# A change to a kernel

A Trainium2 kernel in raw Bass. Each change is traced through the code before it is run; then its result is given, and at the end why.

## The inputs

From the reference program:

~~~python
kernel_name = 'mk_perceiver_d1_seqx_r2_9c17eb'
~~~

The reference program's inputs, by name, type and shape:

~~~text
x: float32 [4, 128, 512]
ctx_1024: float32 [4, 2048, 512]
fside_1x1xSxS2_0: float32 [1, 1, 128, 2048]
L0_xattn_Wq: float32 [512, 512]
L0_xattn_Wk: float32 [512, 512]
L0_xattn_Wv: float32 [512, 512]
L0_xattn_Wo: float32 [512, 512]
L0_attn_lower_bound: float32 [512]
L0_attn_attn_norm_w: float32 [512]
L0_attn_w_i: float32 [512, 512]
L0_attn_w_f: float32 [512, 512]
L0_attn_w_g: float32 [512, 512]
L0_attn_g_norm_w: float32 [512]
L0_attn_w_o: float32 [512, 512]
L0_attn_mlp_norm_w: float32 [512]
L0_attn_w_gate: float32 [2816, 512]
L0_attn_w_down: float32 [512, 1408]
L0_ffn_Wr: float32 [512, 8]
L0_ffn_br: float32 [8]
L0_ffn_W1: float32 [8, 512, 2048]
L0_ffn_b1: float32 [8, 2048]
L0_ffn_W2: float32 [8, 2048, 512]
L0_ffn_b2: float32 [8, 512]
~~~

## The kernel

This version passes the check below. Parts that the changes do not touch are left out, as marked.

~~~python
from contextlib import ExitStack
import concourse.bass as bass
from concourse import mybir
F32 = mybir.dt.float32
F32R = mybir.dt.float32r
BF16 = mybir.dt.bfloat16
I32 = mybir.dt.int32
U32 = mybir.dt.uint32
ALU = mybir.AluOpType
ACT = mybir.ActivationFunctionType
AX = mybir.AxisListType
P = 128
B = 4
D = 512
DT = D // P
KEYS = 2048
HEADS = 16
DH = D // HEADS
# ... lines 19 to 26 left out
BANK = 512
# ... lines 28 to 52 left out
TERNARY = [(mat, k, 2, 0, D) for mat in MATS[0:4] for k in range(0, DT, 2)]
# ... lines 54 to 72 left out
        at = held.index(one)
# ... lines 74 to 83 left out
    def at(self, *key):
        return self.sem, self.value[key]
    def made(self, *key):
        assert self.keys[self.turn] == key, (self.keys[self.turn], key)
        self.turn += 1
        return self.sem, self.by
class Steps:
    def __init__(self, sem):
        self.sem, self.count = sem, 0
    def made(self):
        self.count += 1
        return self.sem, 1
    def last(self):
        return self.sem, self.count
class Ring:
    def __init__(self, banks, first=0):
        self.banks, self.turn, self.of = banks, first, {}
        self.freed = {w: None for w in banks}
    def take(self, use, freed):
        w = self.banks[self.turn % len(self.banks)]
        self.turn += 1
        return w, self.hold(w, use, freed)
# ... lines 106 to 108 left out
        before, self.freed[w], self.of[use] = self.freed[w], freed, w
        return before
def perceiver_block(nc, a, out):
    with ExitStack() as life:
# ... lines 113 to 116 left out
        def events(name, keys, by=1):
            return Events(sem(name), list(keys), by)
        psum = life.enter_context(nc.psum_tensor("psum", [P, 8, BANK], F32))
# ... lines 120 to 123 left out
        x1 = sb("x1", [P, B, D], F32)
# ... lines 125 to 131 left out
        tok = sb("tok", [P, 4, B], F32)
        lower = sb("lower", [P, 2, DT], F32)
# ... lines 134 to 188 left out
        LAST_TURN = turns[-1]
        tensor_own, vector_own, scalar_own, gpsimd_own = (
            Steps(sem(name)) for name in ("tensor_own", "vector_own", "scalar_own", "gpsimd_own"))
# ... lines 192 to 262 left out
        def piece_place(u):
            mat, k, k_count, lo, count = TERNARY[u % len(TERNARY)]
# ... lines 265 to 274 left out
        def tensor_attention(pe):
# ... lines 276 to 392 left out
            def multiply_quad(n):
# ... lines 394 to 397 left out
                pe.wait_ge(*least_made.at(min(BLOCKS * n + BLOCKS, LAST_TURN)))
# ... lines 399 to 453 left out
        def vector_attention(dve):
# ... lines 455 to 461 left out
            def normalise_x():
# ... lines 463 to 468 left out
                for t in range(B):
                    dve.wait_ge(*row_rooted.at(0, t))
                    dve.tensor_scalar(x_in[:, t, :], x_in[:, t, :], meanvar[:, t, 0:1], rstd[:, t:t + 1],
                                      ALU.subtract, ALU.mult).then_inc(*row_normed.made(0, t))
# ... lines 473 to 489 left out
            def add_bias(s, j):
# ... lines 491 to 495 left out
                dve.tensor_tensor_reduce(
                    places_of(s)[:, j, :], psum[:, j, :], biasmap[:, (s % BLOCKS) * BANK:(s % BLOCKS + 1) * BANK], 1.0,
                    HIGHEST, ALU.add, ALU.min, top[:, s % 2, j:j + 1]).then_inc(*biased.made(s, j))
# ... lines 499 to 505 left out
            def mask_top(s):
                dve.wait_ge(*biased.at(s, QUAD - 1))
                dve.tensor_tensor(masked[:, s % 2, :, :],
                                  top[:, s % 2, :].rearrange("p (o j) -> p o j", o=1).broadcast_to([P, RANGES, QUAD]),
                                  own_range.rearrange("p (a o) -> p a o", o=1).broadcast_to([P, RANGES, QUAD]),
                                  ALU.mult).then_inc(*top_masked.made(s))
            def join_ranges(s):
                dve.wait_ge(*top_spread.at(s))
                dve.tensor_reduce(shift[:, s % 2, :], top_out.rearrange("p a j -> p j a"), AX.X,
                                  ALU.min).then_inc(*least_made.made(s))
# ... lines 516 to 518 left out
            def finish(n):
# ... lines 520 to 523 left out
                dve.tensor_tensor(oT[:, :] if n < QUADS - 1 else last, quad_out, inverse[:, :],
                                  ALU.mult).then_inc(*weighted.made(n))
# ... lines 526 to 529 left out
            def find_means():
                dve.wait_ge(*sums_joined.at("all"))
                first = 0
                for mats in (MATS[0:4], MATS[4:5], MATS[5:6]):
                    those = slice(MATS.index(mats[0]), MATS.index(mats[-1]) + 1)
                    count = sum(piece[0] in mats for piece in TERNARY)
                    dve.tensor_reduce(wmean[:, 0, those],
                                      mean_out[:, first:first + count].rearrange("p (m s) -> p m s", m=len(mats)),
                                      AX.X, ALU.add).then_inc(*own.made())
                    dve.wait_ge(*own.last())
                    dve.tensor_scalar(wmean[:, 0, those], wmean[:, 0, those], 1.0 / (P * COLS[mats[0]]), 1e-5,
                                      ALU.mult, ALU.max).then_inc(*own.made())
# ... lines 542 to 545 left out
            def scale_weights(p):
# ... lines 547 to 549 left out
                dve.tensor_scalar(place, place, wmean[:, 1, mat:mat + 1], ROUND_MAGIC, ALU.mult,
                                  ALU.add).then_inc(*scaled.made(p))
# ... lines 552 to 554 left out
            def add_attention(b):
# ... lines 556 to 558 left out
                dve.tensor_tensor(x_kept[:, b, :], psum[:, wo_at[b], :], x_kept[:, b, :],
                                  ALU.add).then_inc(*x1_added.made(b))
# ... lines 561 to 600 left out
        def scalar_attention(act):
# ... lines 602 to 611 left out
            def copy_values(h, c, pair):
# ... lines 613 to 616 left out
                act.copy(keys_and_values[:, h % 2, 1, kb * HALF:(kb + 2) * HALF],
                         psum[:, work.of["values", h, c, pair], :]).then_inc(*values_copied.made(h, c, pair))
# ... lines 619 to 624 left out
            def copy_rows():
                for t in range(B):
                    act.wait_ge(*x_turned.at(t))
                    act.copy(xh_hi[:, :, t * P:(t + 1) * P],
                             psum[:, scores.of["x", t], :].rearrange("p (k t) -> p k t", k=DT)).then_inc(
                                 *x_copied.made(t))
            def turn_bias():
                act.wait_ge(*bias_in.at("all"))
                act.activation(bias_ranges[:, :, :].rearrange("p a (k r) -> p a k r", k=KTILES),
                               biasmap[:, :].rearrange("p (k a r) -> p a k r", k=KTILES, a=RANGES), ACT.Copy,
                               scale=-1.0).then_inc(*bias_turned.made("all"))
            def scale_queries():
                for g in range(DT):
                    act.wait_ge(*q_projected.at(g))
                    act.activation(q_all[:, g, :], psum[:, g, :], ACT.Copy,
                                   scale=-float(DH) ** -0.5).then_inc(*q_scaled.made(g))
# ... lines 641 to 648 left out
            def make_ternary(p):
                mat, k, k_count, lo, count = TERNARY[p]
# ... lines 651 to 653 left out
                act.activation(ternary_piece[:, 0:k_count * count], piece_place(len(TERNARY) + p), ACT.Identity,
                               bias=magic[:, 1:2], scale=1.0).then_inc(*made_ternary.made(p))
# ... lines 656 to 686 left out
        def gpsimd_attention(pool):
# ... lines 688 to 702 left out
            for t in range(B):
                pool.wait_ge(*row_measured.at(0, t))
                pool.tensor_scalar(rstd[:, t:t + 1], meanvar[:, t, 1:2], 1.0, 1e-5, ALU.mult,
                                   ALU.add).then_inc(*own.made())
# ... lines 707 to 720 left out
        def sync_attention(sp):
# ... lines 722 to 733 left out
            def load_piece(u):
                p = u % len(TERNARY)
                mat, k, k_count, lo, count = TERNARY[p]
# ... lines 737 to 740 left out
                sp.dma_start(piece_place(u).rearrange("p (k n) -> p k n", k=k_count),
                             rows(a[f"w_{mat}_t"])[:, k:k + k_count, lo:lo + count]).then_inc(*raw_in[u % 2].made(u))
            def store_piece(p):
                mat, k, k_count, lo, count = TERNARY[p]
# ... lines 745 to 749 left out
            def load_early():
# ... lines 751 to 755 left out
                sp.dma_start(x_kept[:, :, :], a["x"].rearrange("b s d -> s b d")).then_inc(*x_loaded.made("again"))
# ... lines 757 to 759 left out
                sp.dma_start(lower[:, 0, :], a["lower"]).then_inc(*lower_in.made("all"))
# ... lines 761 to 805 left out
        x_kept = sb("x_kept", [P, B, D], F32, region_2)
# ... lines 807 to 811 left out
        scan = sb("scan", [P, 2, B, D], F32, region_2)
# ... lines 813 to 815 left out
        up = sb("up", [P, BANK], F32, region_2)
# ... lines 817 to 826 left out
        b2_stack = sb("b2_stack", [STACKED, D], F32R, region_2)
# ... lines 828 to 835 left out
        before = sb("before", [P, P], BF16, region_2)
# ... lines 837 to 839 left out
        best = sb("best", [P, B, 8], F32, region_2)
        best_at = sb("best_at", [P, B, 8], U32, region_2)
        region_2.close()
# ... lines 843 to 849 stand in the diff
        Z_BY_VECTOR = 1
        ROW = D + 4
        PIECES = 8
        PLACES, HIGHS = 13, DT
# ... lines 854 to 863 left out
        tokens = range(B)
# ... lines 865 to 869 left out
        SQUARED = (("a", 0), ("a", 1), ("a", 2), ("state", 0), ("a", 3), ("o", 0), ("state", 1), ("o", 1),
                   ("residual", 0), ("m", 0), ("state", 2), ("o", 2), ("residual", 1), ("m", 1), ("state", 3), ("o", 3),
                   ("residual", 2), ("z", 0), ("m", 2), ("residual", 3), ("z", 1), ("m", 3), ("z", 2), ("z", 3))
# ... lines 873 to 880 left out
        WHOLE_COPIED = (("a", 0), ("a", 1), ("a", 2), ("o", 0), ("a", 3), ("o", 1), ("m", 0), ("o", 2), ("m", 1),
                        ("o", 3), ("m", 2), ("m", 3))
        Z_TURNED = ((0, 0), (0, 1), (0, 2), (1, 0), (1, 1), (1, 2), (2, 0), (2, 1), (2, 2), (3, 0), (3, 1), (3, 2))
# ... lines 884 to 890 stand in the diff
        quantum_ready, factored, rounded = (events(name, order) for name, order in (
            ("quantum_ready", QUANTA), ("factored", FACTORED), ("rounded", ROUNDED)))
        spread_ready, row_turned, row_copied = (events(name, tokens) for name in
                                                ("spread_ready", "row_turned", "row_copied"))
        whole_turned, whole_copied = events("whole_turned", WHOLE_TURNED), events("whole_copied", WHOLE_COPIED)
        z_turned = events("z_turned", Z_TURNED)
        z_copied_v = events("z_copied_v", [(b, Z_BY_VECTOR) for b in tokens])
# ... lines 898 to 911 stand in the diff
            "x2_turned", "x2_copied", "logits_done", "logits_ready"))
        eight = Ring(tuple(range(8)))
        last = QUADS - 1
        def z_copied(b, k):
            return (z_copied_v if k == Z_BY_VECTOR else z_copied_a).at(b, k)
        def z_bank(b, k):
            return psum[:, eight.of["z", b, k], 0:len(z_tiles[k]) * P].rearrange("p (k t) -> p k t", t=P)
# ... lines 919 to 924 left out
        def tensor_recurrence(pe, score, rest_of_turn, multiply_quad, fold_sums, add_attention, add_attention_early):
            def take(use, *freed):
                if use[0] in ("row", "a") and use[1] < EARLY_BATCHES:
                    w, free = work.take(use, freed[0])
                    pe.wait_ge(*free)
                    return w
                w, free = eight.take(use, freed)
                if free is None:
                    ring = scores if w in scores.banks else work
                    free = (ring.freed[w] if w in ring.banks else weighted.at(last),)
                for one in free:
                    pe.wait_ge(*one)
                return w
# ... lines 938 to 940 left out
            def turn_whole(key, b):
                w = take((key, b), whole_copied.at(key, b))
# ... lines 943 to 947 left out
            def turn_quantum(b):
                pe.wait_ge(*spread_ready.at(b))
                w = take(("row", b), row_copied.at(b))
                pe.transpose(psum[:, w, 0:P], spread[:, b, :], ident[:, :]).then_inc(*row_turned.made(b))
            def project(mat, b):
                if (mat, b) == ("f", 0):
                    pe.wait_ge(*ternary_in.at("recurrence"))
                w = take((mat, b), fi_scaled.at(mat, b))
# ... lines 956 to 962 left out
            def project_gate(b):
                w = take(("g", b), g_swished.at(b))
# ... lines 965 to 970 left out
            def turn_state(b):
                w = take(("state", b), gated_rows.at(b))
# ... lines 973 to 977 left out
            def multiply_output(b):
                w = take(("o_product", b), o_added.at(b))
# ... lines 980 to 985 left out
            def multiply_up(b, i):
                lo, count = GROUPS[i]
                if (b, i) == (0, 0):
                    pe.wait_ge(*wq_in.at("gate"))
# ... lines 990 to 996 stand in the diff
                                       tern["gate"][:, k, base + lo:base + lo + count], start=(k == 0),
                                       stop=(k == DT - 1))
                mm.then_inc(*up_done.made(b, i))
            def turn_z(b, k):
                if k == 0:
                    pe.wait_ge(*rounded.at("z", b))
                w = take(("z", b, k), z_copied(b, k))
# ... lines 1004 to 1006 left out
            def multiply_down(b):
                if b == 0:
                    pe.wait_ge(*wv_in.at("down"))
                w = take(("down", b), x2_added.at(b))
# ... lines 1011 to 1016 left out
            def turn_x2(b):
                w = take(("x", b), x2_copied.at(b))
# ... lines 1019 to 1023 left out
            def route(b):
                if b == 0:
                    pe.wait_ge(*route_in.at("b2", GATE_AT[-1]))
                w = take(("logits", b), logits_ready.at(b))
# ... lines 1028 to 1047 left out
            score(LAST_TURN)
            turn_whole("a", 1)
            rest_of_turn(LAST_TURN)
# ... lines 1051 to 1060 left out
            add_attention(B - 1, take(("wo", B - 1), x1_added.at(B - 1)))
# ... lines 1062 to 1121 left out
        def vector_recurrence(dve, begin_turn, join_ranges, transpose_turn, invert_sums, finish, add_attention):
            own = vector_own
            def prepare():
                dve.wait_ge(*lower_in.at("all"))
                dve.wait_ge(*small_in.at("mlp_norm"))
                dve.tensor_scalar(lower[:, 1, :], lower[:, 0, :], -0.5, 0.5, ALU.mult, ALU.add).then_inc(*own.made())
                dve.wait_ge(*own.last())
                dve.tensor_scalar(lower[:, 0, :], lower[:, 0, :], 0.5, 0.5, ALU.mult, ALU.add)
                dve.tensor_scalar(wmean[:, 0, :], wmean[:, 0, :], 1.0 / 127.0, None,
                                  ALU.mult).then_inc(*centred.made("prepared"))
                dve.wait_ge(*centred.at("prepared"))
            def measure_x1(b):
                dve.wait_ge(*x1_added.at(b))
                dve.bn_stats(stats[:, b, :], x_kept[:, b, :]).then_inc(*own.made())
                dve.wait_ge(*own.last())
                dve.bn_aggr(meanvar[:, b, :], stats[:, b, :]).then_inc(*row_measured.made(1, b))
            def centre(b):
                dve.wait_ge(*row_measured.at(1, b))
                dve.scalar_tensor_tensor(rows_f[:, b, :], x_kept[:, b, :], meanvar[:, b, 0:1], gains[:, 0, :],
                                         ALU.subtract, ALU.mult).then_inc(*centred.made(b))
# ... lines 1142 to 1145 left out
            def factor(key, b):
                one = slice(b, b + 1)
                quantum, scaling, root = (scalars(key + part)[:, one] for part in ("_quantum", "_factor", "_rn"))
# ... lines 1149 to 1151 left out
                dve.tensor_scalar(scaling, scaling, root, 127.0, ALU.mult, ALU.mult).then_inc(*factored.made(key, b))
            def scale(mat, b):
# ... lines 1154 to 1157 left out
                dve.scalar_tensor_tensor(
                    scan[:, at, b, :].rearrange("p (c t) -> p c t", c=DT),
                    psum[:, eight.of[mat, b], :].rearrange("p (c t) -> p c t", c=DT), wmean[:, 0, i:i + 1],
# ... lines 1161 to 1167 stand in the diff
                dve.wait_ge(*own.last())
                for c in range(DT):
                    span = slice(c * P, (c + 1) * P)
                    scanning = dve.tensor_tensor_scan(state[:, b, span], scan[:, 1, b, span], scan[:, 0, b, span],
                                                      0.0, ALU.mult, ALU.add)
                scanning.then_inc(*scanned.made(b))
            def gate_state(b):
                dve.wait_ge(*squared.at("state", b))
                dve.wait_ge(*g_gained.at(b))
                dve.tensor_tensor(rows_f[:, b, :], psum[:, eight.of["state", b], :], gate_rows[:, b, :],
                                  ALU.mult).then_inc(*gated_rows.made(b))
            def add_output(b):
                dve.wait_ge(*residual.at(b))
                dve.wait_ge(*o_done.at(b))
                dve.scalar_tensor_tensor(x1[:, b, :], psum[:, eight.of["o_product", b], :], tok[:, 1, b:b + 1],
                                         x1[:, b, :], ALU.mult, ALU.add).then_inc(*o_added.made(b))
            def gate_up(b, i):
                lo, count = GROUPS[i]
                part = z[:, b, lo:lo + count]
                dve.wait_ge(*up_swished.at(b, i))
# ... lines 1188 to 1199 stand in the diff
                dve.scalar_tensor_tensor(x1[:, b, :], psum[:, eight.of["down", b], :], tok[:, 3, b:b + 1],
                                         x1[:, b, :], ALU.mult, ALU.add).then_inc(*x2_added.made(b))
            def measure_x2(b):
                dve.wait_ge(*x2_added.at(b))
                dve.bn_stats(stats[:, b, :], x1[:, b, :]).then_inc(*own.made())
                dve.wait_ge(*own.last())
                dve.bn_aggr(meanvar[:, b, :], stats[:, b, :]).then_inc(*row_measured.made(2, b))
            def normalise_x2(b):
                dve.wait_ge(*row_rooted.at(2, b))
                dve.tensor_scalar(xm[:, b, 0:D], x1[:, b, :], meanvar[:, b, 0:1], scalars("rstd2")[:, b:b + 1],
                                  ALU.subtract, ALU.mult).then_inc(*row_normed.made(2, b))
            def best_of(b):
                dve.wait_ge(*logits_done.at(b))
                dve.tensor_tensor(logits[:, b, :], psum[:, eight.of["logits", b], 0:EXPERTS], br[:, :],
                                  ALU.add).then_inc(*logits_ready.made(b))
# ... lines 1215 to 1222 left out
            join_ranges(EARLY_TURN)
# ... lines 1224 to 1230 left out
            join_ranges(EARLY_TURN + 1)
# ... lines 1232 to 1236 left out
            join_ranges(EARLY_TURN + 2)
# ... lines 1238 to 1241 left out
            peak("a", 2, centred.at(2))
            begin_turn(EARLY_TURN + 3)
            transpose_turn(EARLY_TURN + 2)
# ... lines 1245 to 1252 stand in the diff
            scale("f", 1)
            invert_sums(last)
            finish(last)
            recur(0)
            scale("i", 1)
# ... lines 1258 to 1263 left out
            scale("f", 2)
            factor("o", 0)
            scale("i", 2)
# ... lines 1267 to 1273 left out
            scale("f", 3)
            peak("m", 0, mlp_gained.at(0))
            scale("i", 3)
# ... lines 1277 to 1282 left out
            peak("m", 1, mlp_gained.at(1))
            gate_up(0, 0)
            factor("m", 1)
# ... lines 1286 to 1291 stand in the diff
            peak("m", 2, mlp_gained.at(2))
# ... lines 1293 to 1320 stand in the diff
            measure_x2(2)
            copy_z(3)
            normalise_x2(2)
# ... lines 1324 to 1329 left out
        def scalar_recurrence(act, turn):
            def square(key, b, ready, src, column):
                act.wait_ge(*ready)
                if squared.turn:
                    act.wait_ge(squared.sem, squared.turn)
                act.activation(junk[:, 0:src.shape[-1]], src, ACT.Square,
                               accum_out=scalars(column)[:, b:b + 1]).then_inc(*squared.made(key, b))
            def square_centred(b):
                square("a", b, centred.at(b), rows_f[:, b, :], "a_rn")
            def square_state(b):
                square("state", b, state_turned.at(b), psum[:, eight.of["state", b], :], "state")
            def square_gated(b):
                square("o", b, gated_rows.at(b), rows_f[:, b, :], "o_rn")
            def square_residual(b):
                square("residual", b, o_added.at(b), x1[:, b, :], "residual")
# ... lines 1345 to 1351 stand in the diff
                act.activation(quantised(key, b), quantised(key, b), ACT.Identity, bias=magic[:, 0:1],
                               scale=scalars(key + "_factor")[:, b:b + 1]).then_inc(*rounded.made(key, b))
            def copy_whole(key, b):
                act.wait_ge(*whole_turned.at(key, b))
                act.activation(q_intT[:, :, tokens_of(b)],
                               psum[:, bank_of(key, b), :].rearrange("p (k t) -> p k t", t=P), ACT.Identity,
                               bias=magic[:, 1:2], scale=1.0).then_inc(*whole_copied.made(key, b))
# ... lines 1359 to 1361 left out
            def load_silu():
                act.activation(up[:, 0:1], magic[:, 1:2], ACT.Silu).then_inc(*scalar_own.made())
            def shape_forget(b):
                act.wait_ge(*fi_scaled.at("f", b))
                act.activation(scan[:, 1, b, :], scan[:, 1, b, :], ACT.Tanh, scale=0.5).then_inc(
                    *fi_shaped.made("f", b))
            def swish_input(b):
                act.wait_ge(*fi_scaled.at("i", b))
                act.activation(scan[:, 0, b, :], scan[:, 0, b, :], ACT.Silu).then_inc(*fi_shaped.made("i", b))
            def swish_gate(b):
                act.wait_ge(*g_done.at(b))
                act.activation(gate_rows[:, b, :], psum[:, eight.of["g", b], :], ACT.Silu,
                               scale=tok[:, 0, b:b + 1]).then_inc(*g_swished.made(b))
            def swish_up(b, i):
                lo, count = GROUPS[i]
# ... lines 1377 to 1390 stand in the diff
                               scale=1.0).then_inc(*z_copied_a.made(b, k))
            def keep_residual(b):
                act.wait_ge(*row_rooted.at(1, b))
                act.activation(x1[:, b, :], x_kept[:, b, :], ACT.Identity, bias=scalars("minus_mean")[:, b:b + 1],
                               scale=scalars("rstd1")[:, b:b + 1]).then_inc(*residual.made(b))
            def copy_x2(b):
                act.wait_ge(*x2_turned.at(b))
                act.copy(xmT[:, :, tokens_of(b)],
                         psum[:, eight.of["x", b], :].rearrange("p (k t) -> p k t", k=DT)).then_inc(
# ... lines 1400 to 1405 left out
            copy_quantum(0)
            turn(EARLY_TURN + 2)
            square_centred(2)
# ... lines 1409 to 1430 stand in the diff
            square_gated(0)
            keep_residual(3)
# ... lines 1433 to 1450 left out
            copy_whole("m", 0)
            square_gated(2)
# ... lines 1453 to 1459 stand in the diff
            copy_whole("o", 2)
            swish_up(0, 2)
# ... lines 1462 to 1468 left out
            round_rows("o", 3)
            swish_up(1, 1)
# ... lines 1471 to 1477 stand in the diff
            square_residual(3)
            square_z(1)
            square_gained(3)
# ... lines 1481 to 1487 stand in the diff
            copy_whole("m", 3)
            copy_z(1, 0)
            copy_z(1, 2)
            swish_up(3, 0)
# ... lines 1492 to 1498 stand in the diff
            copy_z(2, 0)
            copy_z(2, 2)
# ... lines 1501 to 1506 left out
        def gpsimd_recurrence(pool):
            own = gpsimd_own
            def root(key, b, eps, width=D):
                dst = scalars(key + "_rn")[:, b:b + 1]
                pool.wait_ge(*squared.at(key, b))
                pool.wait_ge(*own.last())
                pool.tensor_scalar(dst, dst, 1.0 / width, eps, ALU.mult, ALU.add).then_inc(*own.made())
                pool.wait_ge(*own.last())
                pool.tensor_tensor(dst, dst, minus_half[:, 0:1], ALU.pow).then_inc(*own.made())
            def quantum(key, b):
                i = "aomz".index(key)
                one = slice(b, b + 1)
                top_of, step, rn = (scalars(key + part)[:, one] for part in ("_peak", "_quantum", "_rn"))
# ... lines 1520 to 1524 left out
                pool.tensor_scalar(step, top_of, rn, 1e-5, ALU.mult, ALU.max).then_inc(*own.made())
                pool.wait_ge(*own.last())
                pool.tensor_scalar(tok[:, i, one], step, wmean[:, 0, mat:mat + 1], None, ALU.mult).then_inc(
                    *quantum_ready.made(key, b))
            def least_centred(b):
                pool.wait_ge(*row_measured.at(1, b))
                pool.tensor_scalar(scalars("centred")[:, b:b + 1], meanvar[:, b, 1:2], 1e-6 * (1.0 + 1e-6),
                                   1e-6 * 1e-6 * 1e-5, ALU.mult, ALU.add).then_inc(*own.made())
            def least(key, b):
                dst = scalars(key)[:, b:b + 1]
                pool.wait_ge(*squared.at(key, b))
                pool.tensor_scalar(dst, dst, 1e-6 / D, 1e-6 * 1e-6, ALU.mult, ALU.add).then_inc(*own.made())
            def spread_rows(layer, b, rstd):
                pool.wait_ge(*row_measured.at(layer, b))
                pool.tensor_scalar(rstd, meanvar[:, b, 1:2], 1.0, 1e-5, ALU.mult, ALU.add).then_inc(*own.made())
                pool.wait_ge(*own.last())
                return pool.tensor_tensor(rstd, rstd, minus_half[:, 0:1], ALU.pow)
            def normalise_x1(b):
# ... lines 1543 to 1545 left out
                pool.tensor_scalar(scalars("minus_mean")[:, b:b + 1], meanvar[:, b, 0:1], rstd, -1.0, ALU.mult,
                                   ALU.mult).then_inc(*row_rooted.made(1, b))
# ... lines 1548 to 1553 left out
            def root_gained(b):
                root("m", b, scalars("residual")[:, b:b + 1])
            def root_z(b):
                root("z", b, 1e-6, INNER)
            def spread_quantum(b):
# ... lines 1559 to 1571 stand in the diff
                                   ALU.mult).then_inc(*g_gained.made(b))
            def gain_residual(b):
# ... lines 1574 to 1588 stand in the diff
                pool.wait_ge(*own.last())
                low = slice(GATE_AT[2], GATE_AT[2] + EXPERTS)
                pool.tensor_tensor(b2_stack[low, :], b2_raw[low, :], b2_stack[low, :].bitcast(F32), ALU.subtract)
# ... lines 1592 to 1619 left out
            spread_quantum(1)
            normalise_x1(2)
            least_centred(2)
# ... lines 1623 to 1631 stand in the diff
            least_centred(3)
            root_centred(3)
# ... lines 1634 to 1640 stand in the diff
            least("residual", 0)
            spread_quantum(3)
            quantum("o", 1)
# ... lines 1644 to 1650 stand in the diff
            quantum("o", 2)
            gain_gate(3)
# ... lines 1653 to 1661 stand in the diff
            least("residual", 2)
            root_z(0)
# ... lines 1664 to 1688 stand in the diff
        def sync_recurrence(sp, store_quad):
            lo, hi = FIRST["gate"], FIRST["down"]
            sp.wait_ge(*values_projected.at(STAGES - 1, 0, 1))
            store_quad(last - 1)
            sp.dma_start(ternary[:, lo:hi], ternary_dram[:, lo:hi]).then_inc(*wq_in.made("gate"))
            sp.wait_ge(*attended_in.at(B - 2))
# ... lines 1695 to 1706 left out
            for b in tokens:
# ... lines 1708 to 1743 left out
        JOBS = [(r, 0, width) for r, width in enumerate(WIDTHS)]
        MAIN = len(JOBS)
        for r, width in enumerate(WIDTHS):
            JOBS += [(r, lo, min(P, B * P - lo)) for lo in range(width, B * P, P)]
# ... lines 1748 to 1752 left out
        routed_v = events("routed_v", ["apart", "chosen", "meta", "order", *(("first", b) for b in tokens), "b1", "gate", "load",
                                       *(("out", b) for b in tokens)])
        routed_t = events("routed_t", ["places", "gatesT", *(("b2", b) for b in tokens)])
# ... lines 1756 to 1772 left out
        rows_ready_a = events("rows_ready_a", each)
# ... lines 1774 to 1961 left out
        def vector_experts(dve):
# ... lines 1963 to 1976 left out
            dve.tensor_tensor(chosen[:, :, :], onehot[:, 0:B, :], onehot[:, B:2 * B, :],
                              ALU.add).then_inc(*routed_v.made("chosen"))
            dve.wait_ge(*routed_a.at("second"))
            dve.tensor_scalar(apart[:, :, 0], apart[:, :, 1], 1.0, None, ALU.add).then_inc(*own.made())
# ... lines 1981 to 1983 left out
            dve.tensor_tensor(xm[:, :, D + 3], apart[:, :, 1], xm[:, :, D + 2],
                              ALU.mult).then_inc(*routed_v.made("meta"))
            counts = psum[:, 1, 2 * B * EXPERTS:(2 * B + 1) * EXPERTS]
            flat_place, flat_in = (rows[:, :, :].rearrange("p b e -> p (b e)") for rows in (place, place_in))
            def place_by_rank(lo, end):
                n = end - lo
                dve.tensor_tensor(place_at[:, :, lo:end, :],
                                  same[:, lo:end, :].rearrange("p (o r) e -> p o r e", o=1).broadcast_to(
                                      [P, B, n, EXPERTS]),
                                  place[:, :, :].rearrange("p b (o e) -> p b o e", o=1).broadcast_to(
                                      [P, B, n, EXPERTS]), ALU.mult).then_inc(*own.made())
                dve.wait_ge(*own.last())
                dve.tensor_reduce(place_r[:, :, lo:end], place_at[:, :, lo:end, :], AX.X,
                                  ALU.add).then_inc(*own.made())
                dve.wait_ge(*own.last())
            dve.wait_ge(*routed_t.at("places"))
            dve.scalar_tensor_tensor(keys_e[:, :], counts, float(EXPERTS), later_e[:, :], ALU.mult,
                                     ALU.add).then_inc(*own.made())
            dve.tensor_tensor(flat_place, psum[:, 1, B * EXPERTS:2 * B * EXPERTS], token[:, :],
                              ALU.add).then_inc(*own.made())
# ... lines 2004 to 2013 left out
            dve.tensor_tensor(place_in[:, :, :], place_in[:, :, :], chosen[:, :, :], ALU.mult).then_inc(*own.made())
            dve.max_index(order[:, :], ranked[:, :], keys_e[:, :]).then_inc(*routed_v.made("order"))
            dve.wait_ge(*own.last())
            dve.tensor_tensor(place[:, :, :], place[:, :, :], place_in[:, :, :], ALU.add).then_inc(*own.made())
# ... lines 2018 to 2022 left out
            dve.tensor_tensor(b1_at[:, :, :, :],
                              b1_all[:, :, :].rearrange("p (o e) h -> p o h e", o=1).broadcast_to(
                                  [P, EXPERTS, HT, EXPERTS]),
                              same[:, :, :].rearrange("p r (o e) -> p r o e", o=1).broadcast_to(
                                  [P, EXPERTS, HT, EXPERTS]), ALU.mult).then_inc(*own.made())
            dve.wait_ge(*own.last())
            dve.tensor_reduce(b1[:, :, :].rearrange("p r h -> p (r h)"),
                              b1_at[:, :, :, :].rearrange("p r h e -> p (r h) e"), AX.X,
                              ALU.add).then_inc(*routed_v.made("b1"))
# ... lines 2032 to 2034 left out
            def mark_picks(q):
                r, lo, width = JOBS[q]
# ... lines 2037 to 2056 left out
            def gate_slots(q):
                r = JOBS[q][0]
                dve.wait_ge(*gathered.at(q, last_tile(q)))
                for st, count in tiles_of(q):
                    for i in range(2):
                        part = dve.scalar_tensor_tensor(
# ... lines 2063 to 2065 left out
                part.then_inc(*own.made())
# ... lines 2067 to 2071 left out
            def hidden_tile(q, h):
                r, _, width = JOBS[q]
                dve.wait_ge(*hidden_done.at(q, h))
                dve.tensor_scalar(hidden[:, h, 0:width], psum[:, hidden_banks.of["hidden", q, h], 0:width],
                                  b1[:, r, h:h + 1], 0.0, ALU.add, ALU.max).then_inc(*hidden_v.made(q, h))
# ... lines 2077 to 2091 left out
            def gate_output(q):
# ... lines 2093 to 2097 left out
                dve.tensor_scalar(y_rows[0:count, q % 2, st, :], psum[0:count, spare_banks.of["y", q, st], :],
                                  slot_gate[0:count, q % 2, st, 2:3], None, ALU.mult).then_inc(*y_ready_v.made(q))
            def add_b2(b):
                dve.wait_ge(*routed_t.at("b2", b))
                dve.tensor_tensor(x1[:, b, :], psum[:, b2_banks[b].of["b2", b], :], x1[:, b, :],
                                  ALU.add).then_inc(*routed_v.made("out", b))
# ... lines 2104 to 2149 left out
            dve.tensor_tensor(gate[:, :, :], gate[:, :, :], gate_second[:, :, :], ALU.add).then_inc(*own.made())
# ... lines 2151 to 2169 left out
        def scalar_experts(act):
# ... lines 2171 to 2173 left out
            def copy_gates():
                act.wait_ge(*routed_t.at("gatesT"))
                act.copy(gateT[:, :], psum[0:STACKED, spare_banks.of["gatesT"], :]).then_inc(
# ... lines 2177 to 2210 left out
            def gate_output(q):
# ... lines 2212 to 2221 left out
                act.activation(y_rows[0:count, q % 2, 0, :], psum[0:count, w, :], ACT.Copy,
                               scale=slot_gate[0:count, q % 2, 0, 2:3]).then_inc(*y_ready_a.made(q))
# ... lines 2224 to 2259 left out
        def gpsimd_experts(pool):
# ... lines 2261 to 2272 left out
            def scatter(q):
# ... lines 2274 to 2280 left out
                for st, count in tiles_of(q):
                    pool.indirect_dma_start(
                        out_rows, bass.IndirectOffsetOnAxis(ap=row_id[0:count, q % IDS, st:st + 1], axis=0),
                        y_rows[0:count, q % 2, st, :], None, bounds_check=B * P - 1,
                        compute_op=ALU.add).then_inc(*scattered.made(q, st))
# ... lines 2286 to 2301 left out
        def sync_experts(sp):
# ... lines 2303 to 2308 left out
            def load_piece(q, i, at):
                at_place = place_of(q, i)
                if PIECES * q + i >= PLACES:
                    used, part = divmod(PIECES * q + i - PLACES, PIECES)
                    if part < DT:
                        sp.wait_ge(*hidden_done.at(used, 4 * part + 3))
                    elif part < PIECES - 1:
                        sp.wait_ge(*w2_used.at(used, part - DT))
# ... lines 2317 to 2320 left out
                else:
                    lo = (i - DT) * DT * P
# ... lines 2323 to 2329 left out
            for b in tokens:
                sp.wait_ge(*routed_v.at("out", b))
                sp.dma_start(out[b], x1[:, b, :]).then_inc(*out_begun.made(b))
# ... lines 2333 to 2392 left out
~~~

## The check

Each version is built for the chip and then run in the instruction-level simulator with its race detector on. The run must end, and the outputs must be finite and agree with the reference within bounds. A version can fail by a data race, a semaphore race, a deadlock, NaN or inf, wrong values, a read of memory that it has not written, or a refusal by the build. The simulator fills memory that was never written with NaN and refuses most reads of bytes that still belong to an earlier tile.

## Change 1, to the kernel above

~~~diff
--- before.py
+++ after.py
@@ -843,7 +843,6 @@
         tern = {mat: ternary[:, FIRST[mat]:FIRST[mat] + COLS[mat]].rearrange(
             "p (k n) -> p k n", n=2 * INNER if mat == "gate" else D) for mat in MATS}
         GROUPS = ((0, BANK), (BANK, BANK), (2 * BANK, INNER - 2 * BANK))
-        SHARED = 1
         FILL = {("state", 1): 4, ("o", 0): 7, ("o_product", 0): 2, ("f", 3): 3, ("g", 2): 3, ("x", 3): 3, ("logits", 3): 2,
                 "chosen": 4, "picks": 6}
         z_tiles = tuple(range(k0, min(k0 + QUAD, IT)) for k0 in range(0, IT, QUAD))
@@ -884,7 +883,7 @@
         Z_COPIED = ((0, 0), (0, 2), (1, 0), (1, 2), (2, 0), (2, 2), (3, 0), (3, 2))
         UP_DONE = ((0, 0), (0, 1), (0, 2), (1, 0), (1, 1), (1, 2), (2, 0), (2, 1), (2, 2), (3, 0), (3, 1), (3, 2))
         UP_SWISHED = ((0, 0), (0, 1), (0, 2), (1, 0), (1, 1), (1, 2), (2, 0), (2, 1), (2, 2), (3, 0), (3, 1), (3, 2))
-        UP_GATED = ((0, 0), (0, 2), (1, 0), (1, 2), (2, 0), (2, 2), (3, 0), (3, 2))
+        UP_GATED = UP_SWISHED
         centred = events("centred", ["prepared", *tokens])
         gated_rows, mlp_gained = events("gated_rows", tokens), events("mlp_gained", tokens)
         squared, peaked = events("squared", SQUARED), events("peaked", PEAKED)
@@ -898,14 +897,12 @@
         z_copied_a = events("z_copied_a", Z_COPIED)
         fi_order = [(mat, b) for b in tokens for mat in "fi"]
         fi_done, fi_scaled, fi_shaped = (events(name, fi_order) for name in ("fi_done", "fi_scaled", "fi_shaped"))
-        bounded = events("bounded", tokens)
         scanned, state_turned = events("scanned", tokens), events("state_turned", tokens)
         g_done, g_swished, g_gained = (events(name, tokens) for name in ("g_done", "g_swished", "g_gained"))
         o_done, o_added, residual, x1_joined = (events(name, tokens) for name in
                                                 ("o_done", "o_added", "residual", "x1_joined"))
         up_done, up_swished, up_gated_v = (events(name, order) for name, order in (
             ("up_done", UP_DONE), ("up_swished", UP_SWISHED), ("up_gated_v", UP_GATED)))
-        up_copied, up_gated_g = events("up_copied", tokens), events("up_gated_g", tokens)
         down_done, x2_added = events("down_done", tokens), events("x2_added", tokens)
         rows_out = events("rows_out", [*tokens, "meta"], 16)
         x2_turned, x2_copied, logits_done, logits_ready = (events(name, tokens) for name in (
@@ -990,7 +987,7 @@
                 if i == 0:
                     pe.wait_ge(*whole_copied.at("m", b))
                 w_gate = take(("gate", b, i), up_swished.at(b, i))
-                w_up = take(("up", b, i), up_copied.at(b) if i == SHARED else up_gated_v.at(b, i))
+                w_up = take(("up", b, i), up_gated_v.at(b, i))
                 for w, base in ((w_gate, 0), (w_up, INNER)):
                     for k in range(DT):
                         mm = pe.matmul(psum[:, w, 0:count], q_intT[:, k, tokens_of(b)],
@@ -1161,7 +1158,13 @@
                     step_row[:, tokens_of(b)].rearrange("p (o t) -> p o t", o=1).broadcast_to([P, DT, P]), ALU.mult,
                     ALU.mult).then_inc(*fi_scaled.made(mat, b))
             def recur(b):
-                dve.wait_ge(*bounded.at(b))
+                dve.wait_ge(*fi_shaped.at("f", b))
+                for c in range(DT):
+                    span = scan[:, 1, b, c * P:(c + 1) * P]
+                    bounding = dve.tensor_scalar(span, span, lower[:, 1, c:c + 1], lower[:, 0, c:c + 1], ALU.mult,
+                                                 ALU.add)
+                bounding.then_inc(*own.made())
+                dve.wait_ge(*own.last())
                 dve.wait_ge(*fi_shaped.at("i", b))
                 dve.scalar_tensor_tensor(scan[:, 0, b, :], scan[:, 1, b, :], 1.0, scan[:, 0, b, :], ALU.subtract,
                                          ALU.mult, reverse0=True).then_inc(*own.made())
@@ -1188,12 +1191,15 @@
                 dve.scalar_tensor_tensor(part, psum[:, eight.of["up", b, i], 0:count], tok[:, 2, b:b + 1], part,
                                          ALU.mult, ALU.mult).then_inc(*up_gated_v.made(b, i))
             def peak_z(b):
-                dve.wait_ge(*up_gated_g.at(b))
                 peak("z", b, up_gated_v.at(b, len(GROUPS) - 1))
             def copy_z(b):
                 dve.wait_ge(*z_turned.at(b, Z_BY_VECTOR))
                 dve.tensor_scalar(z_place(b, Z_BY_VECTOR), z_bank(b, Z_BY_VECTOR), ROUND_MAGIC, None,
                                   ALU.subtract).then_inc(*z_copied_v.made(b, Z_BY_VECTOR))
+            def join_residual(b):
+                dve.wait_ge(*mlp_gained.at(b))
+                dve.wait_ge(*squared.at("residual", b))
+                dve.tensor_tensor(x1[:, b, :], x_kept[:, b, :], x1[:, b, :], ALU.add).then_inc(*x1_joined.made(b))
             def add_down(b):
                 dve.wait_ge(*x1_joined.at(b))
                 dve.wait_ge(*down_done.at(b))
@@ -1245,8 +1251,8 @@
             join_ranges(EARLY_TURN + 3)
             factor("a", 2)
             begin_turn(LAST_TURN)
+            join_ranges(LAST_TURN)
             transpose_turn(EARLY_TURN + 3)
-            join_ranges(LAST_TURN)
             scale("f", 0)
             transpose_turn(LAST_TURN)
             scale("i", 0)
@@ -1286,6 +1292,7 @@
             gate_state(3)
             peak("o", 3, gated_rows.at(3))
             add_output(2)
+            gate_up(0, 1)
             gate_up(0, 2)
             peak_z(0)
             factor("o", 3)
@@ -1293,28 +1300,35 @@
             gate_up(1, 0)
             factor("m", 2)
             factor("z", 0)
+            join_residual(0)
             add_output(3)
+            gate_up(1, 1)
             gate_up(1, 2)
             peak_z(1)
             copy_z(0)
             peak("m", 3, mlp_gained.at(3))
             factor("z", 1)
+            join_residual(1)
             gate_up(2, 0)
             factor("m", 3)
             add_down(0)
             measure_x2(0)
             normalise_x2(0)
             copy_z(1)
+            gate_up(2, 1)
             gate_up(2, 2)
             peak_z(2)
             gate_up(3, 0)
             factor("z", 2)
+            join_residual(2)
+            gate_up(3, 1)
             gate_up(3, 2)
             add_down(1)
             peak_z(3)
             copy_z(2)
             best_of(0)
             factor("z", 3)
+            join_residual(3)
             measure_x2(1)
             normalise_x2(1)
             add_down(2)
@@ -1345,7 +1359,6 @@
             def square_gained(b):
                 square("m", b, mlp_gained.at(b), rows_f[:, b, :], "m_rn")
             def square_z(b):
-                act.wait_ge(*up_gated_g.at(b))
                 square("z", b, up_gated_v.at(b, len(GROUPS) - 1), z[:, b, :], "z_rn")
             def round_rows(key, b):
                 act.wait_ge(*factored.at(key, b))
@@ -1377,14 +1390,6 @@
                 act.wait_ge(*up_done.at(b, i))
                 act.activation(z[:, b, lo:lo + count], psum[:, eight.of["gate", b, i], 0:count], ACT.Silu,
                                scale=tok[:, 2, b:b + 1]).then_inc(*up_swished.made(b, i))
-            def copy_up(b):
-                act.wait_ge(*up_done.at(b, SHARED))
-                if b:
-                    act.wait_ge(*up_gated_g.at(b - 1))
-                else:
-                    act.wait_ge(*scalar_own.last())
-                act.activation(up[:, :], psum[:, eight.of["up", b, SHARED], :], ACT.Copy,
-                               scale=tok[:, 2, b:b + 1]).then_inc(*up_copied.made(b))
             def copy_z(b, k):
                 act.wait_ge(*z_turned.at(b, k))
                 act.activation(z_place(b, k), z_bank(b, k), ACT.Identity, bias=magic[:, 1:2],
@@ -1409,22 +1414,22 @@
             round_rows("a", 1)
             copy_whole("a", 0)
             copy_quantum(1)
+            keep_residual(0)
+            keep_residual(1)
             turn(EARLY_TURN + 3)
             round_rows("a", 2)
             copy_whole("a", 1)
             turn(LAST_TURN)
+            keep_residual(2)
             load_silu()
             shape_forget(0)
             swish_input(0)
             swish_gate(0)
-            keep_residual(0)
             copy_quantum(2)
             copy_whole("a", 2)
             shape_forget(1)
             swish_input(1)
             swish_gate(1)
-            keep_residual(1)
-            keep_residual(2)
             square_state(0)
             square_centred(3)
             swish_gate(2)
@@ -1453,7 +1458,6 @@
             square_residual(1)
             square_gained(1)
             swish_up(0, 0)
-            copy_up(0)
             round_rows("o", 2)
             swish_up(0, 1)
             square_state(3)
@@ -1471,7 +1475,6 @@
             swish_up(1, 2)
             copy_whole("o", 3)
             round_rows("m", 2)
-            copy_up(1)
             round_rows("z", 0)
             copy_whole("m", 2)
             copy_z(0, 0)
@@ -1481,7 +1484,6 @@
             copy_z(0, 2)
             swish_up(2, 0)
             round_rows("z", 1)
-            copy_up(2)
             round_rows("m", 3)
             swish_up(2, 1)
             swish_up(2, 2)
@@ -1492,7 +1494,6 @@
             copy_x2(0)
             square_z(2)
             swish_up(3, 1)
-            copy_up(3)
             swish_up(3, 2)
             round_rows("z", 2)
             square_z(3)
@@ -1559,13 +1560,6 @@
                 pool.wait_ge(*quantum_ready.at("a", b))
                 pool.tensor_copy(spread[:, b, :], scalars("a_quantum")[:, b:b + 1].broadcast_to([P, P])).then_inc(
                     *spread_ready.made(b))
-            def bound(b):
-                pool.wait_ge(*fi_shaped.at("f", b))
-                for c in range(DT):
-                    span = scan[:, 1, b, c * P:(c + 1) * P]
-                    bounding = pool.tensor_scalar(span, span, lower[:, 1, c:c + 1], lower[:, 0, c:c + 1], ALU.mult,
-                                                  ALU.add)
-                bounding.then_inc(*bounded.made(b))
             def gain_gate(b):
                 pool.wait_ge(*g_swished.at(b))
                 pool.tensor_tensor(gate_rows[:, b, :], gate_rows[:, b, :], gains[:, 1, :],
@@ -1574,15 +1568,6 @@
                 pool.wait_ge(*o_added.at(b))
                 pool.tensor_tensor(rows_f[:, b, :], x1[:, b, :], gains[:, 2, :],
                                    ALU.mult).then_inc(*mlp_gained.made(b))
-            def join_residual(b):
-                pool.wait_ge(*o_added.at(b))
-                pool.tensor_tensor(x1[:, b, :], x_kept[:, b, :], x1[:, b, :], ALU.add).then_inc(*x1_joined.made(b))
-            def gate_up(b):
-                lo, count = GROUPS[SHARED]
-                part = z[:, b, lo:lo + count]
-                pool.wait_ge(*up_swished.at(b, SHARED))
-                pool.wait_ge(*up_copied.at(b))
-                pool.tensor_tensor(part, part, up[:, :], ALU.mult).then_inc(*up_gated_g.made(b))
             def split_b2():
                 pool.wait_ge(*route_in.at("b2", GATE_AT[-1]))
                 pool.tensor_copy(b2_stack[:, :], b2_raw[:, :]).then_inc(*own.made())
@@ -1623,9 +1608,7 @@
             root_centred(2)
             quantum("a", 2)
             spread_quantum(2)
-            bound(0)
             gain_gate(0)
-            bound(1)
             gain_gate(1)
             least("state", 0)
             normalise_x1(3)
@@ -1634,7 +1617,6 @@
             root_gated(0)
             quantum("o", 0)
             least("state", 1)
-            bound(2)
             quantum("a", 3)
             root_gated(1)
             gain_residual(0)
@@ -1644,7 +1626,6 @@
             root_gained(0)
             gain_gate(2)
             quantum("m", 0)
-            bound(3)
             gain_residual(1)
             least("state", 2)
             root_gated(2)
@@ -1653,9 +1634,7 @@
             least("residual", 1)
             root_gained(1)
             quantum("m", 1)
-            join_residual(0)
             least("state", 3)
-            gate_up(0)
             root_gated(3)
             quantum("o", 3)
             gain_residual(2)
@@ -1664,25 +1643,19 @@
             root_gained(2)
             quantum("m", 2)
             quantum("z", 0)
-            join_residual(1)
-            join_residual(2)
-            gate_up(1)
             gain_residual(3)
             least("residual", 3)
             root_z(1)
             quantum("z", 1)
             root_gained(3)
             quantum("m", 3)
-            join_residual(3)
-            split_b2()
             normalise_x2(0)
-            gate_up(2)
             router_constants()
             root_z(2)
             quantum("z", 2)
-            gate_up(3)
             root_z(3)
             quantum("z", 3)
+            split_b2()
             normalise_x2(1)
             normalise_x2(2)
             normalise_x2(3)
~~~

### Trace

**1. Hunks in order.**
- `SHARED` goes. `UP_GATED` becomes `UP_SWISHED`, 12 keys instead of 8. The events `bounded`, `up_copied` and `up_gated_g` go.
- PE: the bank of `("up", b, 1)` is now freed by `up_gated_v.at(b, 1)`.
- DVE: `recur` does the bounding of `scan[:, 1, b]` itself. `peak_z` loses one wait. `join_residual` arrives, touching `x1`, `x_kept` and `x1_joined`. `join_ranges(LAST_TURN)` moves ahead of `transpose_turn(EARLY_TURN + 3)`. Four `gate_up(b, 1)` and four `join_residual(b)` calls are added.
- ACT: `copy_up` goes, `square_z` loses one wait, and `keep_residual(0)`, `(1)`, `(2)` move earlier.
- Pool: `bound`, `join_residual` and `gate_up` go. `split_b2` moves after `quantum("z", 3)`.

**2. Event order.** `made` asserts key order. The `gate_up` calls on DVE now run (0,0), (0,1), (0,2), (1,0), (1,1), (1,2), (2,0), (2,1), (2,2), (3,0), (3,1), (3,2), which is exactly `UP_SWISHED`. Values are 1 to 12, so `up_gated_v.at(0, 2)` is 3 and `at(3, 2)` is 12. `x1_joined` is made for 0, 1, 2, 3, and `residual` also for 0, 1, 2, 3. No assertion trips.

**3. `recur`.** Does it read `scan[:, 1, b]` before ACT is done? `dve.wait_ge(*fi_shaped.at("f", b))` follows the Tanh. The four in-place `tensor_scalar` calls cover columns 0–127 up to 384–511. Only the last increments `own`. The Vector queue is strict FIFO, so its completion comes after the other three, and `dve.wait_ge(*own.last())` sits before `scalar_tensor_tensor` reads the result. That wait is needed, since the Trainium skill says a same-engine read after write on VectorE is not safe without a semaphore. It is there.

The pointer scalars `lower[:, 1, c:c + 1]` and `lower[:, 0, c:c + 1]` are both F32; two pointer scalars in one instruction must share a dtype. They are written in `prepare`: row 1 has an `own` wait, and row 0 precedes the `centred` "prepared" increment that DVE then waits for. All operands start at partition 0, so no quadrant mismatch arises.

**4. `gate_up(b, 1)` on DVE.** It takes `GROUPS[1] = (512, 512)`, waits `up_swished.at(b, 1)`, and reads one PSUM tensor, `eight.of["up", b, 1]`, plus `part` in SBUF. One PSUM tensor input is allowed. ACT's swish waited `up_done.at(b, 1)`, which comes after both the gate and the up matmuls, so the bank is complete. ACT no longer reads that bank, so freeing it on `up_gated_v` alone covers its only reader.

The factor `tok[:, 2, b]`, formerly applied by `copy_up`, is in the `scalar_tensor_tensor`, so the value is unchanged.

**5. Readers of `z`.** `peak_z` and `square_z` wait `up_gated_v.at(b, 2)`, value 3(b+1). Groups 0 and 1 are earlier increments of the same engine, so the dropped `up_gated_g` wait is covered.

**6. Bank held longer: can PE stall for ever?** `("up", 0, 1)` is now released after `gate_state(3)`, `peak("o", 3, ...)` and `add_output(2)`. Those need the state-3 and o_product-2 banks from PE. `("up", 0, 2)` already had its release at the same DVE place. ACT's order, `swish_up(0, 1)`, `square_state(3)`, `copy_whole("o", 2)`, `swish_up(0, 2)`, suggests roughly five takes from up(0, 1) to o_product 2, fewer than eight.

For b = 2, DVE first needs `add_down(0)` and `copy_z(1)`. ACT's order and `add_down(0)` suggest down(0), gate(2,2), up(2,2), m3, z(1,0), z(1,1) after up(2,1), again below eight. For b = 3 only `gate_up(3, 0)` stands directly before. PE's exact call list is left out, so this is supported, not proven.

**7. `join_residual`.** It overwrites `x1[:, b]`. Earlier readers are Pool's `gain_residual` and ACT's `square_residual`. The two waits, `mlp_gained.at(b)` and `squared.at("residual", b)`, close both. The write by `add_output` is behind `o_added`, which both readers waited for. `add_down` still waits `x1_joined`.

As to a cycle: `join_residual(0)` precedes `add_output(3)` on DVE. It needs residual square 0 and gain 0, both early. `join_residual(3)` needs ACT's `square_residual(3)`, which needs `add_output(3)`, issued much earlier. `join_residual(2)` needs ("residual", 2), which precedes ("z", 0) in `SQUARED`, and `factor("z", 0)` has already passed. No cycle appears.

**8. `keep_residual` moved up.** It waits `row_rooted.at(1, b)`. Pool makes those keys in order, so rows 0 and 1 come before `normalise_x1(2)`. `spread_quantum(1)` stands directly before that call, so `normalise_x1(1)` precedes it too. ACT's `copy_quantum(1)` already depends on `spread_quantum(1)`, so the first two waits cannot block `turn(EARLY_TURN + 3)`. Row 2 is behind `measure_x1(2)`, needed already by `round_rows("a", 2)`.

It writes `x1` earlier. `x1` is allocated without a region argument and no printed attention line names it, but the lines just before its allocation are left out, so whether it lies on another tensor's released bytes is unseen. Some attention lines are left out.

**9. `join_ranges(LAST_TURN)` earlier.** It overwrites `shift[:, LAST_TURN % 2]`, the slot of EARLY_TURN + 2 if LAST_TURN is EARLY_TURN + 4, as the call sequence implies. `transpose_turn(EARLY_TURN + 2)` stands before `begin_turn(LAST_TURN)` in both versions, so that turn's readers should be finished.

Does `top_spread` for the last turn need the postponed transpose? Its maker is left out. PE prints `score(LAST_TURN)`, `turn_whole("a", 1)`, `rest_of_turn(LAST_TURN)`, and `multiply_quad` is a separate function that itself waits `least_made`. Nothing printed requires the transpose first.

**10. Pool.** The `own` steps recount at build. `split_b2` waits its own copy before the in-place subtraction. Its last instruction shows no increment, so its reader depends on a later Pool event. `normalise_x2(1)` to `(3)` still follow it, and the logits of rows 1 to 3, hence the gates multiplied with b2, depend on their `row_rooted`. If `router_constants` was the awaited event, this chain still orders it. The `route_in` wait now falls later than before, so it adds no earlier block.

**11. Removed ACT block.** `copy_up` was the sole reader gate on `load_silu`'s write to `up`. Nothing printed reads `up` any more, so the lost `scalar_own` wait is harmless.

**12. Weighing.** No fault is established. The riskiest new access is DVE's overwrite of `x1[:, b]` in `join_residual`, closed by `dve.wait_ge(*squared.at("residual", b))` together with the `mlp_gained` wait. What remains is a hang through the reordered `join_ranges` or the longer-held banks, where some lines are unseen. The forecast is a pass.

Verdict before the run: it passes the check (chance of passing: 83 in 100).

### Result

The version passed the check.

## Why change 1 passed

A near version failed with a data race:

~~~text
RaceCondition: Single-core race (core 0)
READ(b2_stack) without proper synchronization with prior op WRITE(b2_stack) which is Pool instruction #242, but this READ is only synchronized with Pool instructions through #241.
Prior Instruction I-17326 :  PL TensorCopy wait:S[router_in]>=96 out=[dt.float32r@b2_stack_set:[[512, 24], [1, 512]]] in=[dt.float32@b2_raw_set:[[512, 24], [1, 512]]]  update:S[gpsimd_own]++1
[cut]
~~~

From that version to this one:

~~~diff
--- before.py
+++ after.py
@@ -1656,8 +1656,8 @@
             root_z(3)
             quantum("z", 3)
+            split_b2()
             normalise_x2(1)
             normalise_x2(2)
             normalise_x2(3)
-            split_b2()
         def sync_recurrence(sp, store_quad):
             lo, hi = FIRST["gate"], FIRST["down"]
~~~

The change's weak spot is the moved `split_b2()`. Its copy increments only `gpsimd_own`, and its closing `ALU.subtract)` into `b2_stack[low, :]` carries no increment, so a reader on another engine needs a later Pool event.

In the near version `split_b2()` came after `normalise_x2(3)`. The message blames its TensorCopy, Pool #242, and says the READ of `b2_stack` is synchronized only through #241, likely the last instruction of `normalise_x2(3)`. The reader is not printed; it is likely a router or b2 matmul.

Here `split_b2()` stands after `quantum("z", 3)` and before `normalise_x2(1)`. The Pool lines of `normalise_x2` are left out, but they very likely signal `row_rooted`. `normalise_x2` on the Vector engine waits with `dve.wait_ge(*row_rooted.at(2, b))`, and `xm`, then likely the turned x2, the logits and the gates, follow. A reader that knows Pool through the last normalisation now also knows both writes of `split_b2`.

The rule comes from the message: an event orders a reader only after Pool instructions up to the one that made it. The Trainium skill's GPSIMD page adds that an instruction completes only when all eight cores have finished, and each core starts the next after its share. `pool.wait_ge(*own.last())` orders the copy before the subtraction. On a chip: not run.

The trace in hindsight. The forecast was right. Step 10 decided it: it saw that the last instruction of `split_b2` has no increment and that "`normalise_x2(1)` to `(3)` still follow it". Step 12 named `join_residual` as riskiest; the near run shows `split_b2`'s placement was the fragile one.

Step 6 is false in "For b = 3 only `gate_up(3, 0)` stands directly before": `factor("z", 2)` and `join_residual(2)` stand between it and `gate_up(3, 1)`. Step 11 is inexact in "sole reader gate": `copy_up` wrote `up`, and its `scalar_own` wait, for b = 0, was there only to order that write after that of `load_silu`, while the reader of `up` was Pool's old `gate_up`; its conclusion that the lost wait is harmless stands.

Steps 6 and 9 rested on left-out lines: the tensor engine's take order and the maker of `top_spread`. The pass settles both doubts, the longer-held banks and the earlier `join_ranges(LAST_TURN)`, for the simulator. Step 10 argued the link from gates to `b2_stack` without the reader's printed lines.

To carry over. When a producer whose last write has no increment of its own is moved along its queue, check that the event its reader relies on is made by a compute instruction or a drain after it, not by a nop or a DMA; here, with no other signal added, `split_b2()` had to come before the last `normalise_x2`.
